# A change to a kernel

A Trainium2 kernel in Tile for eight cores. Each change is traced through the code before it is run; then its result is given, and at the end why.

## The inputs

From the reference program:

~~~python
kernel_name = 'mk_xattn_seq_d2_seqx_r4_2575f5'
~~~

The reference program's inputs, by name, type and shape, before any split over the cores:

~~~text
x: bfloat16 [16, 256, 512]
ctx_2048: bfloat16 [16, 256, 512]
L0_xattn_theta_w: bfloat16 [128, 256]
L0_xattn_theta_b: bfloat16 [128]
L0_xattn_phi_w: bfloat16 [128, 256]
L0_xattn_phi_b: bfloat16 [128]
L0_xattn_g_w: bfloat16 [128, 256]
L0_xattn_g_b: bfloat16 [128]
L0_xattn_w_w: bfloat16 [256, 128]
L0_xattn_w_b: bfloat16 [256]
L0_xattn_bn_gamma: bfloat16 [256]
L0_xattn_bn_beta: bfloat16 [256]
L0_xattn_bn_mean: bfloat16 [256]
L0_xattn_bn_var: bfloat16 [256]
L1_xattn_Wq: bfloat16 [32, 256]
L1_xattn_bq: bfloat16 [32]
L1_xattn_Wk: bfloat16 [32, 256]
L1_xattn_bk: bfloat16 [32]
L1_xattn_Wv: bfloat16 [256, 256]
L1_xattn_bv: bfloat16 [256]
~~~

## The kernel

This version passes the check below.

~~~python
import concourse.bass as bass
import concourse.tile as tile
from concourse import mybir
from concourse import replica_groups as rg
from concourse.masks import make_identity
BF = mybir.dt.bfloat16
F32 = mybir.dt.float32
ALU = mybir.AluOpType
ACTF = mybir.ActivationFunctionType
AX = mybir.AxisListType
ET = mybir.EngineType
NB = 2
C = 256
N = 512
EPS = 1e-5
PROGRAM = """
Tphi PE 0
wphi DVE -1
Tg PE 1
wg DVE -1
pg0_2 PE 1
pg0_0 PE 0
Tkq PE 2
Tth PE 3
wth ACT -1
epg0_2 DVE -1
pg0_1 PE 1
epg0_0 DVE -1
pg0_3 PE 0
th0m PE 3
wkq DVE -1
epg0_1 DVE -1
epg0_3 DVE -1
s_ POOL -1
ws0 POOL -1
cv POOL -1
fbv POOL -1
qx0 PE 2
M0 PE 0
th0 ACT -1
ws1 DVE -1
Zm PE 1
Tw PE 4
MT0 DVE -1
wsT DVE -1
k0m PE 5
Z ACT -1
QAm0 PE -1
pg1_0 PE 1
bqm PE 4
QA0 DVE -1
q0m PE -1
k0 ACT -1
pg1_1 PE 0
epg1_0 DVE -1
bq2 ACT -1
Tv PE 4
qp0 ACT -1
S0 PE 2,5,3,6
A0m PE 1
th1m PE 7
wv ACT -1
A0 ACT -1
epg1_1 DVE -1
mx0_1 DVE -1
M1 PE 4
th1 ACT -1
ex0_1 ACT -1
mx0_0 DVE -1
ex0_0 ACT -1
v0_0m PE 1
k1m PE 0
MT1 DVE -1
QAm1 PE -1
mx0_3 DVE -1
xb0_1 POOL -1
rc0_1 DVE -1
v0_1m PE 7
v0_1 ACT -1
QA1 DVE -1
q1m PE 4
k1 DVE -1
dg0_1 POOL -1
T0_1 PE 2
rc0_0 DVE -1
dg0_0 DVE -1
qp1 DVE -1
v0_0 ACT -1
ex0_3 ACT -1
xb0_0 POOL -1
T0_0 PE 7
et0_0 ACT -1
S1 PE 4,0,5,1
et0_1 DVE -1
mx0_2 DVE -1
ex0_2 ACT -1
rc0_3 DVE -1
mx1_2 DVE -1
ex1_2 ACT -1
wy0_0 PE 2,6
av0_1_0 PE -1
av0_0_0 PE -1
av0_0_1 PE -1
dg0_3 POOL -1
fin0_0_0 DVE -1
rc0_2 DVE -1
av0_1_1 PE -1
T0_3 PE 3
dg0_2 DVE -1
fin0_0_1 DVE -1
ship0_0_0 POOL -1
A1m PE 2
et0_3 ACT -1
rc1_2 DVE -1
T0_2 PE 7
et0_2 ACT -1
wy0_1 PE 5,6
A1 ACT -1
av0_3_0 PE -1
ship0_0_1 POOL -1
mx1_3 DVE -1
ex1_3 ACT -1
av0_2_0 PE -1
mx1_1 DVE -1
fin0_1_0 DVE -1
dg1_2 DVE -1
rc1_3 DVE -1
av0_2_1 PE -1
av0_3_1 PE -1
fin0_1_1 DVE -1
ship0_1_0 POOL -1
dg1_3 DVE -1
v1_1m PE 2
ex1_1 ACT -1
rc1_1 DVE -1
dg1_1 DVE -1
T1_2 PE 5
v1_1 ACT -1
ship0_1_1 POOL -1
et1_2 ACT -1
v1_0m PE 6
mx1_0 DVE -1
T1_3 PE 0
v1_0 ACT -1
et1_3 DVE -1
ex1_0 ACT -1
T1_1 PE 2
wy1_1 PE 1,7
av1_2_0 PE -1
av1_3_0 PE -1
rc1_0 DVE -1
fin1_1_0 DVE -1
dg1_0 DVE -1
av1_2_1 PE -1
ship1_1_0 POOL -1
av1_3_1 PE -1
wy1_0 PE 4,0
et1_1 ACT -1
T1_0 PE 1
av1_1_1 PE -1
et1_0 ACT -1
av1_1_0 PE -1
av1_0_0 PE -1
fin1_1_1 DVE -1
ship1_1_1 POOL -1
fin1_0_0 DVE -1
av1_0_1 PE -1
ship1_0_0 POOL -1
fin1_0_1 DVE -1
ship1_0_1 POOL -1
"""
def input_shard_spec():
    s = (("core_a", "core_b", "hbm"), None, None)
    return {"x": s, "ctx_2048": s}
def kernel(tc, ins, outs):
    nc = tc.nc
    out = outs[0]
    program = [ln.split() for ln in PROGRAM.split("\n") if ln.strip()]
    bank_of = {nm: [int(v) for v in bk.split(",")] for nm, _, bk in program}
    eng_of = {nm: e for nm, e, _ in program}
    with (
        tc.tile_pool(name="const", bufs=1) as cp,
        tc.tile_pool(name="ps", bufs=1, space=bass.MemoryType.PSUM) as pp,
        tc.manual_schedule(engines={ET.PE, ET.DVE, ET.Activation, ET.SP, ET.Pool}),
    ):
        def bank(nm, shape, dt=F32, which=0):
            j = bank_of[nm][which]
            return pp.tile(shape, dt, name=f"bank{j}", tag=f"bank{j}")
        def sb(shape, dt, name):
            return cp.tile(shape, dt, name=name)
        def per_batch(shape, dt, name):
            return [cp.tile(shape, dt, name=f"{name}_{b}") for b in range(NB)]
        c2 = per_batch([128, 2, N], BF, "c2")
        xt = per_batch([128, 2, N], BF, "xt")
        xb = per_batch([128, 2, N], F32, "xb")
        phi_n = sb([128, C], BF, "phi_n")
        g_n = sb([128, C], BF, "g_n")
        th_n = sb([128, C], BF, "th_n")
        wv_n = sb([128, 2, C], BF, "wv_n")
        ww_n = sb([128, 2, 128], BF, "ww_n")
        wq_n = sb([32, C], BF, "wq_n")
        wk_n = sb([32, C], BF, "wk_n")
        pgb = sb([128, 256], BF, "pgb")
        vc = sb([128, 16], BF, "vc")
        ident = sb([128, 128], BF, "ident")
        junk = sb([128, 512], BF, "junk")
        wpg = sb([128, 2, 256], BF, "wpg")
        wvT = sb([128, 2, 256], BF, "wvT")
        wkq = sb([128, 4, 4, 32], BF, "wkq")
        wthT = sb([128, 2, 128], BF, "wthT")
        wkT = [wkq[:, cc, :, :].rearrange("p a b -> p (a b)") for cc in range(2)]
        wqT4 = [wkq[:, 2 + cc, :, :].rearrange("p a b -> p (a b)") for cc in range(2)]
        wqT = [wkq[:, 2 + cc, 0, :] for cc in range(2)]
        wsT = sb([128, 256], BF, "wsT")
        Z = sb([128, 32], BF, "Z")
        ws_n = sb([128, 2, 128], BF, "ws_n")
        s_ = sb([128, 2], F32, "s_")
        mhalf = sb([128, 2], F32, "mhalf")
        vpe = sb([128, 2], F32, "vpe")
        cvec = sb([128, 2], F32, "cvec")
        cvb = sb([128, 2], BF, "cvb")
        fb = sb([128, 2], F32, "fb")
        bq2 = sb([128, 1], F32, "bq2")
        pgT = per_batch([128, 4, 256], BF, "pgT")
        vT = per_batch([128, 4, 256], BF, "vT")
        kr = per_batch([128, N], BF, "kr")
        th = per_batch([128, N], BF, "th")
        MT = per_batch([128, 128], BF, "MT")
        QA = per_batch([128, 32], BF, "QA")
        A = per_batch([128, 256], BF, "A")
        qp = per_batch([128, 128], BF, "qp")
        E = per_batch([128, 4, N], BF, "E")
        ETt = per_batch([128, 4, N], BF, "ET")
        rx = [[sb([128, 8, 2, 256], BF, f"rx_{b}_{h}") for h in range(2)] for b in range(NB)]
        nmax = [[sb([128, 1], F32, f"nm_{b}_{i}") for i in range(4)] for b in range(NB)]
        ssum = [[sb([128, 1], F32, f"ss_{b}_{i}") for i in range(4)] for b in range(NB)]
        rs = [[sb([128, 1], F32, f"rs_{b}_{i}") for i in range(4)] for b in range(NB)]
        dg = [[sb([128, 128], BF, f"dg_{b}_{i}") for i in range(4)] for b in range(NB)]
        V_TH, V_BQ, V_BK, V_VAR, V_GAM, V_BET, V_MEAN, V_WB, V_BV = 0, 1, 2, 3, 5, 7, 9, 11, 13
        ctx, x = ins["ctx_2048"], ins["x"]
        CS = [slice(0, 128), slice(128, 256)]
        HS = [slice(0, 256), slice(256, 512)]
        def big(src, b):
            return src[b, :, :].rearrange("(t p) n -> p t n", p=128)
        def col(eng, where, nm):
            eng.dma_start(out=vc[:, where:where + 2], in_=ins[nm][:].rearrange("(t p) -> p t", p=128))
        nc.vector.memset(junk[:], 0.0)
        warm_act = sb([128, 8], F32, "warm_act")
        two = "(t p) c -> p t c"
        make_identity(nc, ident[:])
        nc.sync.dma_start(out=phi_n[:], in_=ins["L0_xattn_phi_w"][:, :])
        nc.scalar.dma_start(out=g_n[:], in_=ins["L0_xattn_g_w"][:, :])
        nc.sync.dma_start(out=c2[0][:], in_=big(ctx, 0))
        nc.scalar.dma_start(out=wk_n[:], in_=ins["L1_xattn_Wk"][:, :])
        nc.scalar.activation(out=warm_act[:], in_=junk[:, 0:8], func=ACTF.Exp)
        nc.sync.dma_start(out=th_n[:], in_=ins["L0_xattn_theta_w"][:, :])
        nc.sync.dma_start(out=wq_n[:], in_=ins["L1_xattn_Wq"][:, :])
        nc.sync.dma_start(out=xt[0][:], in_=big(x, 0))
        nc.sync.dma_start(out=ww_n[:], in_=ins["L0_xattn_w_w"][:, :].rearrange(two, p=128))
        for where, nm in ((V_WB, "L0_xattn_w_b"), (V_MEAN, "L0_xattn_bn_mean"), (V_BET, "L0_xattn_bn_beta")):
            col(nc.sync, where, nm)
        nc.sync.dma_start(out=c2[1][:], in_=big(ctx, 1))
        nc.sync.dma_start(out=wv_n[:], in_=ins["L1_xattn_Wv"][:, :].rearrange(two, p=128))
        nc.sync.dma_start(out=vc[:, V_BQ:V_BQ + 1], in_=ins["L1_xattn_bq"][:].unsqueeze(1).partition_broadcast(4))
        nc.sync.dma_start(out=xt[1][:], in_=big(x, 1))
        col(nc.sync, V_BV, "L1_xattn_bv")
        nc.gpsimd.dma_start(out=pgb[:, 0:128], in_=ins["L0_xattn_phi_b"][:].partition_broadcast(128))
        nc.gpsimd.dma_start(out=pgb[:, 128:256], in_=ins["L0_xattn_g_b"][:].partition_broadcast(128))
        col(nc.gpsimd, V_VAR, "L0_xattn_bn_var")
        col(nc.gpsimd, V_GAM, "L0_xattn_bn_gamma")
        nc.gpsimd.dma_start(out=vc[:, V_BK:V_BK + 1], in_=ins["L1_xattn_bk"][:].unsqueeze(1).partition_broadcast(4))
        nc.gpsimd.dma_start(out=vc[:, V_TH:V_TH + 1], in_=ins["L0_xattn_theta_b"][:].unsqueeze(1))
        wj = pp.tile([128, 512], F32, name="bank7", tag="bank7")
        for _ in range(4):
            nc.tensor.matmul(wj[:], lhsT=junk[:, 0:128], rhs=junk[:], start=True, stop=True)
        P = {}
        mm = nc.tensor.matmul
        def copy(nm, dst, src):
            (nc.vector.tensor_copy if eng_of[nm] == "DVE" else nc.scalar.copy)(out=dst, in_=src)
        def copy_bias(nm, dst, src, bias):
            if eng_of[nm] == "DVE":
                nc.vector.tensor_scalar(dst, src, bias, None, op0=ALU.add)
            else:
                nc.scalar.activation(out=dst, in_=src, func=ACTF.Identity, bias=bias)
        def gp(nm):
            return nc.vector if eng_of[nm] == "DVE" else nc.gpsimd
        ops = {}
        def op(fn, nm, *a):
            ops[nm] = lambda: fn(nm, *a)
        def o_Tw2(nm, src):
            t = P[nm] = bank(nm, [128, 2, 128], BF)
            for cc in range(2):
                nc.tensor.transpose(t[:, cc, :], src[:, CS[cc]], ident[:])
            n = 256 if nm == "Tphi" else 512
            mm(wj[:, 0:n], lhsT=junk[:, 0:128], rhs=junk[:, 0:n], start=True, stop=True)
        op(o_Tw2, "Tphi", phi_n)
        op(o_Tw2, "Tg", g_n)
        op(lambda nm: copy(nm, wpg[:, :, 0:128], P["Tphi"][:]), "wphi")
        op(lambda nm: copy(nm, wpg[:, :, 128:256], P["Tg"][:]), "wg")
        def o_Tkq(nm):
            t = P["tkq"] = bank(nm, [128, 4, 32], BF)
            for i, src in enumerate((wk_n, wk_n, wq_n, wq_n)):
                nc.tensor.transpose(t[:, i, :], src[:, CS[i % 2]], ident[0:32, 0:32])
        def o_Tth(nm):
            t = P["tth"] = bank(nm, [128, 2, 128], BF)
            for cc in range(2):
                nc.tensor.transpose(t[:, cc, :], th_n[:, CS[cc]], ident[:])
        op(o_Tkq, "Tkq")
        op(o_Tth, "Tth")
        op(lambda nm: copy(nm, wkq[:], P["tkq"][:].unsqueeze(2).to_broadcast([128, 4, 4, 32])), "wkq")
        op(lambda nm: copy(nm, wthT[:], P["tth"][:]), "wth")
        def o_Tv(nm):
            t = P["tv"] = bank(nm, [128, 4, 128], BF)
            for i, src in enumerate((wv_n[:, 0, CS[0]], wv_n[:, 1, CS[0]], wv_n[:, 0, CS[1]], wv_n[:, 1, CS[1]])):
                nc.tensor.transpose(t[:, i, :], src, ident[:])
        op(o_Tv, "Tv")
        op(lambda nm: copy(nm, wvT[:].rearrange("p a b -> p (a b)"), P["tv"][:].rearrange("p a b -> p (a b)")), "wv")
        def o_Tw(nm):
            t = P["tw"] = bank(nm, [128, 2, 128], BF)
            for i in range(2):
                nc.tensor.transpose(t[:, i, :], ws_n[:, i, :], ident[:])
        op(o_Tw, "Tw")
        op(lambda nm: copy(nm, wsT[:], P["tw"][:].rearrange("p a b -> p (a b)")), "wsT")
        def o_s(nm):
            nc.gpsimd.memset(mhalf[:], -0.5)
            nc.gpsimd.tensor_scalar(vpe[:], vc[:, V_VAR:V_VAR + 2], EPS, None, op0=ALU.add)
            nc.gpsimd.tensor_tensor(out=s_[:], in0=vpe[:], in1=mhalf[:], op=ALU.pow)
            nc.gpsimd.tensor_tensor(out=s_[:], in0=s_[:], in1=vc[:, V_GAM:V_GAM + 2], op=ALU.mult)
        op(o_s, "s_")
        for t in range(2):
            op(lambda nm, t: gp(nm).tensor_scalar(ws_n[:, t, :], ww_n[:, t, :], s_[:, t:t + 1], None, op0=ALU.mult), f"ws{t}", t)
        def o_cv(nm):
            g = nc.gpsimd
            g.tensor_tensor(out=cvec[:], in0=vc[:, V_WB:V_WB + 2], in1=vc[:, V_MEAN:V_MEAN + 2], op=ALU.subtract)
            g.tensor_tensor(out=cvec[:], in0=cvec[:], in1=s_[:], op=ALU.mult)
            g.tensor_tensor(out=cvec[:], in0=cvec[:], in1=vc[:, V_BET:V_BET + 2], op=ALU.add)
            g.tensor_copy(out=cvb[:], in_=cvec[:])
        op(o_cv, "cv")
        op(lambda nm: nc.gpsimd.tensor_tensor(out=fb[:], in0=cvec[:], in1=vc[:, V_BV:V_BV + 2], op=ALU.add), "fbv")
        def o_Zm(nm):
            t = P["z"] = bank(nm, [128, 32])
            for i in range(2):
                mm(t[:], lhsT=ws_n[:, i, :], rhs=wqT[i], start=i == 0, stop=i == 1)
        op(o_Zm, "Zm")
        op(lambda nm: copy(nm, Z[:], P["z"][:]), "Z")
        def o_bqm(nm):
            t = P["bq"] = bank(nm, [128, 1])
            for i in range(2):
                mm(t[:], lhsT=wqT4[i], rhs=cvb[:, i:i + 1], start=i == 0, stop=i == 1)
        op(o_bqm, "bqm")
        op(lambda nm: copy_bias(nm, bq2[:], P["bq"][:], vc[:, V_BQ:V_BQ + 1]), "bq2")
        def pg_mm(ps, b, m):
            for cc in range(2):
                mm(ps, lhsT=c2[b][:, cc, m * 128:(m + 1) * 128], rhs=wpg[:, cc, :], start=cc == 0, stop=cc == 1)
        def o_pg0(nm, m):
            P[nm] = bank(nm, [128, 256])
            pg_mm(P[nm][:], 0, m)
        def o_pg1(nm, mp):
            P[nm] = bank(nm, [128, 2, 256])
            for mi in range(2):
                pg_mm(P[nm][:, mi, :], 1, mp * 2 + mi)
        for m in range(4):
            op(o_pg0, f"pg0_{m}", m)
            op(lambda nm, m: nc.vector.tensor_tensor(out=pgT[0][:, m, :], in0=P[nm[1:]][:], in1=pgb[:], op=ALU.add), f"epg0_{m}", m)
        for mp in range(2):
            op(o_pg1, f"pg1_{mp}", mp)
            op(lambda nm, mp: nc.vector.tensor_tensor(out=pgT[1][:, mp * 2:mp * 2 + 2, :], in0=P[nm[1:]][:],
                                                      in1=pgb[:].unsqueeze(1).to_broadcast([128, 2, 256]), op=ALU.add), f"epg1_{mp}", mp)
        def o_proj(nm, wT, src):
            P[nm] = bank(nm, [128, N])
            for cc in range(2):
                mm(P[nm][:], lhsT=wT(cc), rhs=src[:, cc, :], start=cc == 0, stop=cc == 1)
        def o_vm(nm, b, mp):
            P[nm] = bank(nm, [128, 2, 256])
            for mi in range(2):
                m = mp * 2 + mi
                for cc in range(2):
                    mm(P[nm][:, mi, :], lhsT=c2[b][:, cc, m * 128:(m + 1) * 128], rhs=wvT[:, cc, :], start=cc == 0, stop=cc == 1)
        def o_M(nm, b):
            P[nm] = bank(nm, [128, 160])
            for m in range(4):
                mm(P[nm][:, 0:128], lhsT=pgT[b][:, m, 128:256], rhs=pgT[b][:, m, 0:128], start=m == 0, stop=m == 3)
        def o_MT(nm, b):
            src = P[f"M{b}"][:, 0:128]
            if eng_of[nm] == "DVE":
                nc.vector.tensor_scalar(MT[b][:], src, 1.0 / N, None, op0=ALU.mult)
            else:
                nc.scalar.mul(MT[b][:], src, 1.0 / N)
        def o_Am(nm, b):
            P[nm] = bank(nm, [128, 256])
            mm(P[nm][:], lhsT=MT[b][:], rhs=wsT[:], start=True, stop=True)
        def o_qx(nm, b):
            ps = P[f"q{b}"] = bank(nm, [128, 128])
            for i in range(4):
                for cc in range(2):
                    mm(ps[32 * i:32 * i + 32, :], lhsT=wqT[cc], rhs=xt[b][:, cc, i * 128:(i + 1) * 128],
                       start=cc == 0, stop=False, tile_position=(0, 32 * i))
        def o_qm(nm, b):
            if f"qx{b}" not in bank_of:
                o_qx(nm, b)
            ps = P[f"q{b}"]
            for i in range(4):
                mm(ps[32 * i:32 * i + 32, :], lhsT=QA[b][:], rhs=th[b][:, i * 128:(i + 1) * 128],
                   start=False, stop=True, tile_position=(0, 32 * i))
        def o_S(nm, b):
            for i in range(4):
                ps = P[f"S{b}_{i}"] = bank(nm, [128, N], which=i)
                r = slice(32 * i, 32 * i + 32)
                mm(ps[:], lhsT=qp[b][r, :], rhs=kr[b][r, :], start=True, stop=True, tile_position=(32 * i, 0))
        def o_mx(nm, b, i):
            nc.vector.tensor_reduce(out=nmax[b][i][:], in_=P[f"S{b}_{i}"][:], axis=AX.X, op=ALU.max, negate=True)
        def o_ex(nm, b, i):
            nc.scalar.activation(out=E[b][:, i, :], in_=P[f"S{b}_{i}"][:], func=ACTF.Exp, bias=nmax[b][i][:], accum_out=ssum[b][i][:])
        def o_T(nm, b, i):
            P[nm] = bank(nm, [128, 4, 128])
            for j in range(4):
                mm(P[nm][:, j, :], lhsT=E[b][:, i, j * 128:(j + 1) * 128], rhs=dg[b][i][:], start=True, stop=True)
        def o_xb(nm, b, h):
            for cc in range(2):
                nc.gpsimd.tensor_scalar(xb[b][:, cc, HS[h]], xt[b][:, cc, HS[h]], fb[:, cc:cc + 1], None, op0=ALU.add)
        def o_wy(nm, b, h):
            if len(bank_of[nm]) == 2:
                O = [bank(nm, [128, 256], which=cc) for cc in range(2)]
            else:
                P[f"O{b}_{h}"] = bank(nm, [128, 2, 256])
                O = [P[f"O{b}_{h}"][:, cc, :] for cc in range(2)]
            for cc in range(2):
                P[f"O{b}_{h}_{cc}"] = O[cc]
                mm(O[cc][:, 0:256], lhsT=A[b][:, CS[cc]], rhs=th[b][:, HS[h]], start=cc == 0 or len(bank_of[nm]) == 2, stop=False,
                   skip_group_check=True)
        def o_av(nm, b, i, ccs):
            h, ii = divmod(i, 2)
            for cc in ccs:
                for j in range(4):
                    mm(P[f"O{b}_{h}_{cc}"][:, ii * 128:(ii + 1) * 128], lhsT=vT[b][:, j, CS[cc]],
                       rhs=ETt[b][:, j, i * 128:(i + 1) * 128], start=False, stop=j == 3, skip_group_check=True)
        def o_fin(nm, b, h, c):
            for cc in range(c.start, c.stop):
                if f"xb{b}_{h}" in bank_of:
                    nc.vector.tensor_tensor(out=rx[b][h][:, 0, cc, :], in0=P[f"O{b}_{h}_{cc}"][:, 0:256], in1=xb[b][:, cc, HS[h]], op=ALU.add)
                else:
                    nc.vector.scalar_tensor_tensor(out=rx[b][h][:, 0, cc, :], in0=P[f"O{b}_{h}_{cc}"][:, 0:256], scalar=fb[:, cc:cc + 1],
                                                   in1=xt[b][:, cc, HS[h]], op0=ALU.add, op1=ALU.add)
        outv = out[:, :, :].rearrange("(r b) (t p) n -> p b r t n", b=NB, p=128)
        pieces = []
        def o_ship(nm, b, h, c):
            pieces.append((b, h, c))
        def groups(pi):
            return ((1, 4), (4, 8)) if pi < 2 else ((0, 4), (4, 8)) if pi in (2, 4, 5) else ((0, 8),)
        sem0 = [sum(len(groups(q)) for q in range(pi)) for pi in range(9)]
        def ship_all(cl):
            for arm in tc.SwitchCoreId(engines=[ET.Pool, ET.SP], n=128):
                rank = arm.logical % 8
                base = arm.logical - rank
                if rank == 0:
                    cl.wait_entry_barrier(synchronizes=[r[:, 1:8, :, :] for rr in rx for r in rr])
                    for b, h, c in pieces[0:2]:
                        nc.sync.dma_start(out=outv[:, b, 0, c.start, HS[h]], in_=rx[b][h][:, 0, c.start, :])
                    for pi, (b, h, c) in enumerate(pieces):
                        rx_, t = rx[b][h], c.start
                        for gi, (lo, hi) in enumerate(groups(pi)):
                            inc = sum(rg.get_cc_xor_peer_info(base + r, r).peer_dma_mask.bit_count() for r in range(max(lo, 1), hi))
                            cl.wait_inc(cl.sems[sem0[pi] + gi], inc, acquire=[rx_[:, max(lo, 1):hi, t, :]])
                            nc.sync.dma_start(out=outv[:, b, lo:hi, t, HS[h]], in_=rx_[:, lo:hi, t, :])
                else:
                    info = rg.get_cc_xor_peer_info(arm.logical, rank)
                    for pi, (b, h, c) in enumerate(pieces):
                        rx_ = rx[b][h]
                        cl.remote_dma(rx_[:, rank, c, :], rx_[:, 0, c, :], remote_sem=cl.sems[sem0[pi] + (1 if len(groups(pi)) == 2 and rank >= 4 else 0)],
                                      pid=info.peer_pid, routing_id=info.peer_routing_id, dma_engine_mask=info.peer_dma_mask)
        BOTH = slice(0, 2)
        for b in range(NB):
            op(o_proj, f"k{b}m", lambda cc: wkT[cc], c2[b])
            op(lambda nm, b: copy_bias(nm, kr[b][:], P[nm + "m"][:], vc[:, V_BK:V_BK + 1]), f"k{b}", b)
            op(o_proj, f"th{b}m", lambda cc: wthT[:, cc, :], xt[b])
            op(lambda nm, b: copy_bias(nm, th[b][:], P[nm + "m"][:], vc[:, V_TH:V_TH + 1]), f"th{b}", b)
            for m in range(2):
                op(o_vm, f"v{b}_{m}m", b, m)
                op(lambda nm, b, m: copy(nm, vT[b][:, m * 2:m * 2 + 2, :], P[nm + "m"][:]), f"v{b}_{m}", b, m)
            op(o_M, f"M{b}", b)
            op(o_MT, f"MT{b}", b)
            op(lambda nm, b: mm(P[f"M{b}"][:, 128:160], lhsT=MT[b][:], rhs=Z[:], start=True, stop=True), f"QAm{b}", b)
            op(lambda nm, b: copy(nm, QA[b][:], P[f"M{b}"][:, 128:160]), f"QA{b}", b)
            op(o_Am, f"A{b}m", b)
            op(lambda nm, b: copy(nm, A[b][:], P[f"A{b}m"][:]), f"A{b}", b)
            op(o_qx, f"qx{b}", b)
            op(o_qm, f"q{b}m", b)
            op(lambda nm, b: copy_bias(nm, qp[b][:], P[f"q{b}"][:], bq2[:]), f"qp{b}", b)
            op(o_S, f"S{b}", b)
            for i in range(4):
                op(o_mx, f"mx{b}_{i}", b, i)
                op(o_ex, f"ex{b}_{i}", b, i)
                op(lambda nm, b, i: nc.vector.reciprocal(out=rs[b][i][:], in_=ssum[b][i][:]), f"rc{b}_{i}", b, i)
                op(lambda nm, b, i: gp(nm).tensor_scalar(dg[b][i][:], ident[:], rs[b][i][:], None, op0=ALU.mult), f"dg{b}_{i}", b, i)
                op(o_T, f"T{b}_{i}", b, i)
                op(lambda nm, b, i: copy(nm, ETt[b][:, :, i * 128:(i + 1) * 128], P[f"T{b}_{i}"][:]), f"et{b}_{i}", b, i)
                op(o_av, f"av{b}_{i}", b, i, (0, 1))
                for cc in range(2):
                    op(o_av, f"av{b}_{i}_{cc}", b, i, (cc,))
            for h in range(2):
                op(o_xb, f"xb{b}_{h}", b, h)
                op(o_wy, f"wy{b}_{h}", b, h)
                op(o_fin, f"fin{b}_{h}", b, h, BOTH)
                op(o_ship, f"ship{b}_{h}", b, h, BOTH)
                for cc in range(2):
                    op(o_fin, f"fin{b}_{h}_{cc}", b, h, slice(cc, cc + 1))
                    op(o_ship, f"ship{b}_{h}_{cc}", b, h, slice(cc, cc + 1))
        nship = sum(nm.startswith("ship") for nm in ops if nm in bank_of)
        with tc.collective(replica_groups=[list(range(8))], shared_outs=[r[:, 1:8, :, :] for rr in rx for r in rr], sems=sem0[nship]) as cl:
            for nm, _, _ in program:
                ops[nm]()
            ship_all(cl)
~~~

## The check

Each version is built for the chip and then run in the instruction-level simulator with its race detector on. The run must end, and the outputs must be finite and agree with the reference within bounds. A version can fail by a data race, a semaphore race, a deadlock, NaN or inf, wrong values, a read of memory that it has not written, or a refusal by the build. The simulator fills memory that was never written with NaN and refuses most reads of bytes that still belong to an earlier tile. Tile gives a tile its slot at its first write; tiles of one tag take their slots in the order in which the code first writes them, while other ready work may be reordered; a deadlock over slots is found when the kernel is built. The race detector takes semaphore waits and drains, with what follows from them, as order. Queue order serves between TensorE's matmuls and transposes, except in the row-tile case below; on another engine it does not order a compute instruction's write after an earlier compute instruction's read, whatever the distance. It also counts as data races, when nothing orders them, two engines on one PSUM bank and 32-partition quadrant, reads included; two matmuls from different row tiles of one tiling mode into one bank and quadrant; and two Pool instructions in which different Q7 cores both read or both write the same 16 partitions, the cores being counted from each operand's start partition. A wait on an engine's compute instruction covers its earlier compute instructions. Most reads of SBUF or PSUM bytes last written under another tensor's name are refused, padding included.

## Change 1, to the kernel above

~~~diff
--- before.py
+++ after.py
@@ -276,7 +276,7 @@
         P = {}
         mm = nc.tensor.matmul
         def copy(nm, dst, src):
-            (nc.vector.tensor_copy if eng_of[nm] == "DVE" else nc.scalar.copy)(out=dst, in_=src)
+            (nc.gpsimd.tensor_copy if nm=="v1_0" else nc.vector.tensor_copy if eng_of[nm] == "DVE" else nc.scalar.copy)(out=dst, in_=src)
         def copy_bias(nm, dst, src, bias):
             if eng_of[nm] == "DVE":
                 nc.vector.tensor_scalar(dst, src, bias, None, op0=ALU.add)
~~~

### Trace

1. The diff has one hunk, in `copy(nm, dst, src)`. For `nm=="v1_0"` the callee becomes `nc.gpsimd.tensor_copy` in place of the engine chosen by `eng_of`. Every other name keeps its old choice. Touched are the source `P["v1_0m"]`, the destination `vT[1][:, 0:2, :]`, and the Pool queue. No tag, shape or semaphore constant is edited.

2. Which call reaches the new branch? The line is `op(lambda nm, b, m: copy(nm, vT[b][:, m * 2:m * 2 + 2, :], P[nm + "m"][:]), f"v{b}_{m}", b, m)`. First trip b=0, m=0 gives nm `v0_0`, which goes to ACT by its row `v0_0 ACT -1`. Trip b=0, m=1 gives `v0_1`, also ACT. Trip b=1, m=0 gives `v1_0`, which matches the new test. Last trip b=1, m=1 gives `v1_1`, ACT. Other users of `copy` are `wphi`, `wg`, `wkq`, `wth`, `wv`, `wsT`, `Z`, `QA0`, `QA1`, `A0`, `A1` and the `et` names, none equal to `v1_0`. So exactly one instruction changes.

3. Is that one instruction emitted at all? PROGRAM holds the row `v1_0 ACT -1`, after `T1_3 PE 0`, and the final loop `for nm, _, _ in program: ops[nm]()` runs each row. The branch is live on every core, outside the `SwitchCoreId` arms. The engine column still says ACT, but the new conditional is tested before `eng_of`, so the column has no effect here.

4. Where does the source live? `v1_0m PE 6` runs `o_vm`, with `P[nm] = bank(nm, [128, 2, 256])`. `bank` returns `pp.tile(shape, dt, name=f"bank{j}", tag=f"bank{j}")`, with j=6 and dt F32. The pool `pp` is opened with `space=bass.MemoryType.PSUM`. The tile is 2 × 256 × 4 = 2048 bytes per partition, one whole bank. The source `P["v1_0m"][:]` is therefore a PSUM operand, written by four matmuls: m=0 with cc=0,1 and m=1 with cc=0,1.

5. Is a GpSimd read of that operand legal? The Trainium skill's PSUM page says GpSimd can neither read nor write PSUM, and that an op of that engine with a PSUM operand fails the compiler back end's BIR verifier. The destination `vT[1]` is BF in SBUF from `cp`, which is legal in itself; the fault lies with the input alone.

6. Could something route the copy away from Pool? The call names `nc.gpsimd` explicitly; it is not `nc.any`, so the engine is not left to the scheduler. The context `tc.manual_schedule(engines={ET.PE, ET.DVE, ET.Activation, ET.SP, ET.Pool})` includes Pool, so the instruction stays on Pool in program order. The skill's GPSIMD page likewise lists PSUM access as none and sends anything touching PSUM to VectorE or ScalarE. Nothing printed stages the value through SBUF first.

7. Do the passing code's Pool ops show PSUM reads? `o_s`, `o_cv`, `fbv` and `o_xb` use `vc`, `vpe`, `s_`, `cvec`, `fb` and `xt`, all from `cp`. `ws0` reads `ww_n`; `dg0_1` and `dg0_3` read `ident` and `rs`. All are SBUF, so the new instruction is the only Pool one with a PSUM source.

8. Would order or slots fail earlier? Queue placement: on Pool the copy falls after `ship0_1_1` and before `ship1_1_0`, but `o_ship` only appends to `pieces`, so the Pool neighbours are `xb0_0` before it and the collective's arms after it. Its input needs `v1_0m` on PE, which needs `c2[1]` and `wvT`; neither depends on later Pool work. The consumers are `av1_*`, which read `vT[1][:, j, ...]` for j=0..3, and they come later in the program. Bank 6 is not named again after `v1_0m`: later rows use 5, 0, 2, 1, 7 and 4. No cycle over slots forms.

9. Would a race or value fault rank first? Those need a run, and the copy would move the same bytes with the same F32 to BF conversion. A GpSimd operand in PSUM is met at build, ahead of any run, on every schedule.

10. Weighing: one certain fault, a GpSimd `tensor_copy` whose `in_` is PSUM bank 6. It does not depend on timing or on the core. The forecast is that the build refuses the kernel over this operand.

Verdict before the run: the build refuses it (chance of passing: 2 in 100).

### Result

The version was refused by the build.

~~~text
ValueError: I-520 (InstTensorCopy): ins[0], tensor 'bank6_509', is in PSUM, which the Pool engine (nc.gpsimd) cannot read or write, and the compiler refuses it. Issue this instruction on nc.vector or nc.scalar, or give it a tensor in SBUF
~~~

## Why change 1 failed

Another version passed the same check. Against the failing version (the hunks that bear on the fault; 7 others are left out):

~~~diff
--- before.py
+++ after.py
@@ -276,7 +276,7 @@
         P = {}
         mm = nc.tensor.matmul
         def copy(nm, dst, src):
-            (nc.gpsimd.tensor_copy if nm=="v1_0" else nc.vector.tensor_copy if eng_of[nm] == "DVE" else nc.scalar.copy)(out=dst, in_=src)
+            (nc.vector.tensor_copy if eng_of[nm] == "DVE" else nc.scalar.copy)(out=dst, in_=src)
         def copy_bias(nm, dst, src, bias):
             if eng_of[nm] == "DVE":
                 nc.vector.tensor_scalar(dst, src, bias, None, op0=ALU.add)
~~~

The build names an `InstTensorCopy` whose `ins[0]` is `bank6_509`, in PSUM, on the Pool engine. The change makes `copy` call `nc.gpsimd.tensor_copy if nm=="v1_0"`. The row `v1_0 ACT -1` is in PROGRAM, and `for nm, _, _ in program: ops[nm]()` runs it. The new test stands ahead of the `eng_of` test, so the ACT column no longer counts.

The source is `P[nm + "m"][:]`, that is `P["v1_0m"]`. The row `v1_0m PE 6` and `P[nm] = bank(nm, [128, 2, 256])` put it in tag `bank6` of the pool `pp`, opened with `space=bass.MemoryType.PSUM`. It takes 2 × 256 × 4 = 2048 bytes per partition, a full bank. The destination `vT[1]` is in SBUF and plays no part.

The deciding rule is in the message and in the Trainium skill's PSUM page alike: GpSimd cannot access PSUM. No order of events enters.

The repair's line `(nc.vector.tensor_copy if eng_of[nm] == "DVE" else nc.scalar.copy)` lets the engine column decide `v1_0` again, so it goes to VectorE or ScalarE (ScalarE by the printed row), and both may read PSUM. That removes the illegal operand and so cures the fault. In the passing kernel the same PSUM source was protected by that engine choice.

On a chip. The build refuses this version, so no program exists and nothing reaches a chip.

The trace in hindsight. Steps 4 and 5 decided it: `v1_0m` lies in PSUM bank 6 and the copy was put on Pool. Step 8 errs twice. "the Pool neighbours are xb0_0 before it" is false: the row `dg0_3 POOL -1` comes after `xb0_0` and before `v1_0`, so `dg0_3` is the previous Pool compute op. "later rows use 5, 0, 2, 1, 7 and 4" is false: `T1_2 PE 5` stands before `v1_0m`, and the later rows use 0, 2, 1, 7 and 4; bank 6 is indeed not reused. Step 6's "stays on Pool in program order" rests partly on unseen scheduler behaviour; the message confirms the engine. Steps 8 and 9 on slots, races and values were not run.

To carry over. When a change moves a copy to `nc.gpsimd`, trace both operands to their pools: a source or destination in a PSUM pool is refused, whatever engine a schedule table names.
